# A change to a kernel

A Trainium2 kernel in raw Bass. Each change is traced through the code before it is run; then its result is given, and at the end why.

## The inputs

From the reference program:

~~~python
kernel_name = 'mk_dlrm_tower_d1_rec_r8_547c8e'
~~~

The reference program's inputs, by name, type and shape:

~~~text
r_bottom_output: float32 [512, 128]
ids: int32 [512, 26]
tbl_0: float32 [125000, 128]
tbl_1: float32 [1000, 128]
tbl_2: float32 [1000, 128]
tbl_3: float32 [12500, 128]
tbl_4: float32 [1000, 128]
tbl_5: float32 [12500, 128]
tbl_6: float32 [12500, 128]
tbl_7: float32 [12500, 128]
tbl_8: float32 [1250, 128]
tbl_9: float32 [12500, 128]
tbl_10: float32 [12500, 128]
tbl_11: float32 [12500, 128]
tbl_12: float32 [1250, 128]
tbl_13: float32 [1250, 128]
tbl_14: float32 [12500, 128]
tbl_15: float32 [1250, 128]
tbl_16: float32 [1000, 128]
tbl_17: float32 [1000, 128]
tbl_18: float32 [1000, 128]
tbl_19: float32 [1250, 128]
tbl_20: float32 [1000, 128]
tbl_21: float32 [1000, 128]
tbl_22: float32 [1250, 128]
tbl_23: float32 [1250, 128]
tbl_24: float32 [1000, 128]
tbl_25: float32 [1000, 128]
W_top1: float32 [479, 512]
b_top1: float32 [512]
W_top2: float32 [512, 256]
b_top2: float32 [256]
W_top3: float32 [256, 1]
~~~

## The kernel

This version passes the check below.

~~~python
from contextlib import ExitStack
import concourse.bass as bass
from concourse import mybir
F32 = mybir.dt.float32
F32R = mybir.dt.float32r
I32 = mybir.dt.int32
ALU = mybir.AluOpType
ACT = mybir.ActivationFunctionType
B = 512
D = 128
TABLES = 26
NF = TABLES + 1
LANES = 128
TILES = B // LANES
Q = 4
QP = 32
U = LANES // Q
LOOKED_UP = [1, 2, 4, 16, 17, 18, 20, 21, 24, 25]
NL = len(LOOKED_UP)
GATHERED = [i for i in range(TABLES) if i not in LOOKED_UP]
NG = len(GATHERED)
SLOTS = [0] + [i + 1 for i in GATHERED + LOOKED_UP]
GROUP = 4
GROUPS = [range(a, min(a + GROUP, NG + 1)) for a in range(1, NG + 1, GROUP)]
TURNS = len(GROUPS)
ROWS = 1000
KP = 125
KC = ROWS // KP
HALF = KC // 2
SPREAD = 112
DELTAS = NF // 2
ZG = 9
ZC = NF // ZG
ZK = ZG * DELTAS
H1, H2 = 512, 256
M1, M2 = H1 // 128, H2 // 128
UNIT = 16
UNITS = U // UNIT
BANKS = 4
WARM_UP = 14
OH_RING = 3
HL_RING = 2
RAW_RING = 3
ID_RING = 4
def slot_of(j):
    return 1 + NG + j
def work_order():
    order = []
    behind = {1: (0, 0), 2: (0, 1), 3: (0, 2), 4: (0, 3), 6: (1, 0), 7: (1, 1), 8: (1, 2)}
    for j in range(NL):
        order += [("compare", j, 0), ("look", j, 0)]
        if j in behind:
            order.append(("turn", *behind[j]))
    order += [("gram", 0, 0), ("turn", 1, 3), ("gram", 0, 1), ("gram", 1, 0), ("turn", 2, 0), ("pairs", 0, 0),
              ("gram", 1, 1), ("l1", 0, 0), ("l1", 0, 1), ("turn", 2, 1), ("turn", 2, 2), ("l2", 0, 0), ("l2", 0, 1),
              ("pairs", 1, 0), ("turn", 2, 3), ("l3", 0, 0), ("gram", 2, 0), ("turn", 3, 0), ("gram", 2, 1),
              ("l1", 1, 0), ("l1", 1, 1), ("turn", 3, 1), ("pairs", 2, 0), ("l2", 1, 0), ("l2", 1, 1),
              ("turn", 3, 2), ("l3", 1, 0), ("turn", 3, 3), ("gram", 3, 0), ("gram", 3, 1),
              ("l1", 2, 0), ("l1", 2, 1), ("pairs", 3, 0), ("l2", 2, 0), ("l2", 2, 1), ("l1", 3, 0), ("l1", 3, 1),
              ("l3", 2, 0), ("l2", 3, 0), ("l2", 3, 1), ("l3", 3, 0)]
    return order
ORDER = work_order()
USES = [use for use in ORDER if use[0] not in ("compare", "gram")]
def bank(step, i, part=0):
    return USES.index((step, i, part)) % BANKS
def turn_count(t, g):
    return TURNS * t + g + 1
def tower(nc, bottom, ids, ids_t, tables, w1, b1, w2, b2, w3, out):
    ctx = ExitStack()
    with ctx:
        def sb(name, shape, dt=F32):
            return ctx.enter_context(nc.sbuf_tensor(name, shape, dt))
        def sem(name):
            return ctx.enter_context(nc.semaphore(name))
        ids_sb = sb("ids_sb", [128, TILES * TABLES], I32)
        bot = sb("bot", [128, B])
        rows = sb("rows", [128, TILES, NG, D])
        emb = sb("emb", [128, TILES, LANES, QP])
        gram = sb("gram", [128, 2, NF, U])
        pairs = sb("pairs", [128, NF - 1 + DELTAS, QP])
        z = sb("z", [128, NF * DELTAS])
        zt = sb("zt", [ZK, 2, ZC, LANES])
        h1 = sb("h1", [128, 2, M1, LANES])
        h2 = sb("h2", [128, 2, M2, LANES])
        y = sb("y", [1, B])
        raw = sb("raw", [KP, RAW_RING, KC * D])
        hi = sb("hi", [KP, HL_RING, KC * D], F32R)
        lo = sb("lo", [KP, HL_RING, KC * D], F32R)
        ids_b = sb("ids_b", [128, ID_RING, B], I32)
        onehot = sb("onehot", [KP, OH_RING, HALF, B], F32R)
        row_i = sb("row_i", [KP, KC], I32)
        row_f = sb("row_f", [KP, KC])
        ident = sb("ident", [128, 128])
        w1z = sb("w1z", [ZK, ZC, H1])
        w1b = sb("w1b", [128, H1])
        w2_sb = sb("w2_sb", [128, M1, H2])
        w3_sb = sb("w3_sb", [128, M2])
        b1_sb = sb("b1_sb", [128, M1])
        b2_sb = sb("b2_sb", [128, M2])
        ring = ctx.enter_context(nc.psum_tensor("ring", [128, BANKS, 512], F32))
        gps = ctx.enter_context(nc.psum_tensor("gps", [128, 2 * UNITS, 512], F32))
        ids_in = sem("ids_in")
        bot_in = sem("bot_in")
        w_in = sem("w_in")
        first_raw_in = sem("first_raw_in")
        raw_in = [sem(f"raw_in{k}") for k in range(RAW_RING)]
        idb_in = [sem(f"idb_in{k}") for k in range(ID_RING)]
        rows_in = [[sem(f"rows_in{t}_{g}") for g in range(TURNS)] for t in range(TILES)]
        out_done = sem("out_done")
        ident_set = sem("ident_set")
        ones_set = sem("ones_set")
        pad_set = sem("pad_set")
        row_set = sem("row_set")
        row_ready = sem("row_ready")
        hi_ready = sem("hi_ready")
        lo_ready = sem("lo_ready")
        oh_ready = sem("oh_ready")
        oh_used = sem("oh_used")
        turned = sem("turned")
        emb_look = sem("emb_look")
        emb_bot = sem("emb_bot")
        emb_turned = sem("emb_turned")
        gram_done = sem("gram_done")
        cut_act = sem("cut_act")
        cut_dve = sem("cut_dve")
        pairs_ready = sem("pairs_ready")
        z_ready = sem("z_ready")
        pairs_done = sem("pairs_done")
        zt_ready = sem("zt_ready")
        l1_done = sem("l1_done")
        h1_act = sem("h1_act")
        h1_dve = sem("h1_dve")
        l2_done = sem("l2_done")
        h2_act = sem("h2_act")
        h2_dve = sem("h2_dve")
        l3_done = sem("l3_done")
        y_ready = sem("y_ready")
        block = ctx.enter_context(nc.Block())
        @block.sync
        def _(sp):
            def load_ids(j):
                if j >= ID_RING:
                    sp.wait_ge(oh_ready, 2 * (j - ID_RING + 1))
                sp.dma_start(ids_b[:, j % ID_RING, :],
                             ids_t[j:j + 1, :].broadcast_to([128, B])).then_inc(idb_in[j % ID_RING], 16)
            def load_rows(j, c0, c1, landed):
                table = tables[LOOKED_UP[j]].rearrange("(p k) d -> p (k d)", k=KC)
                for p0, p1 in ((0, SPREAD), (SPREAD, KP)):
                    sp.dma_start(raw[p0:p1, j % RAW_RING, c0 * D:c1 * D],
                                 table[p0:p1, c0 * D:c1 * D]).then_inc(landed, 16)
            load_ids(0)
            load_rows(0, 0, HALF, first_raw_in)
            load_rows(0, HALF, KC, raw_in[0])
            for j in range(1, NL):
                load_ids(j)
                if j >= RAW_RING:
                    sp.wait_ge(lo_ready, 2 * (j - RAW_RING + 1))
                load_rows(j, 0, KC, raw_in[j % RAW_RING])
                if j == NL // 2:
                    sp.dma_start(bot[:], bottom).then_inc(bot_in, 16)
            sp.dma_start(w1z[:], w1[0:ZC * ZK, :].rearrange("(c k) n -> k c n", c=ZC)).then_inc(w_in, 16)
            sp.dma_start(w1b[:], w1[ZC * ZK:, :]).then_inc(w_in, 16)
            sp.dma_start(w2_sb[:], w2.rearrange("(c k) n -> k c n", c=M1)).then_inc(w_in, 16)
            sp.dma_start(w3_sb[:], w3).then_inc(w_in, 16)
            sp.dma_start(b1_sb[:], b1).then_inc(w_in, 16)
            sp.dma_start(b2_sb[:], b2).then_inc(w_in, 16)
            for t in range(TILES):
                sp.wait_ge(y_ready, t + 1)
                sp.dma_start(out[t * LANES:(t + 1) * LANES, :].rearrange("b o -> o b"),
                             y[:, t * LANES:(t + 1) * LANES]).then_inc(out_done, 16)
            sp.wait_ge(out_done, 16 * TILES)
        @block.gpsimd
        def _(pool):
            nc.gpsimd.iota(row_i[:], pattern=[[1, KC]], base=0, channel_multiplier=KC).then_inc(row_set, 1)
            pool.wait_ge(ones_set, 1)
            nc.gpsimd.affine_select(out=ident[:], in_=ident[:], compare_op=ALU.is_equal, fill=0.0, base=0,
                                    pattern=[[-1, 128]], channel_multiplier=1).then_inc(ident_set, 1)
            pool.wait_ge(ids_in, 16)
            for t in range(TILES):
                for g, slots in enumerate(GROUPS):
                    for slot in slots:
                        table = GATHERED[slot - 1]
                        col = t * TABLES + table
                        nc.gpsimd.indirect_dma_start(
                            out=rows[:, t, slot - 1, :], out_offset=None, in_=tables[table],
                            in_offset=bass.IndirectOffsetOnAxis(ap=ids_sb[:, col:col + 1], axis=0),
                        ).then_inc(rows_in[t][g], 16)
        @block.scalar
        def _(act):
            def split(j):
                if j >= HL_RING:
                    act.wait_ge(oh_used, 2 * (j - HL_RING + 1))
                if j == 0:
                    act.wait_ge(first_raw_in, 32)
                    nc.scalar.copy(hi[:, 0, 0:HALF * D], raw[:, 0, 0:HALF * D]).then_inc(hi_ready, 1)
                    act.wait_ge(raw_in[0], 32)
                    nc.scalar.copy(hi[:, 0, HALF * D:], raw[:, 0, HALF * D:]).then_inc(hi_ready, 1)
                    return
                act.wait_ge(raw_in[j % RAW_RING], 32 * (j // RAW_RING + 1))
                nc.scalar.copy(hi[:, j % HL_RING, :], raw[:, j % RAW_RING, :]).then_inc(hi_ready, 2)
            act.dma_start(ids_sb[:], ids).then_inc(ids_in, 16)
            for step, t, part in ORDER:
                if step == "compare":
                    if t == 0:
                        for j in range(HL_RING):
                            split(j)
                elif step == "look":
                    if t + HL_RING < NL:
                        split(t + HL_RING)
                    act.wait_ge(oh_used, 2 * (t + 1))
                    nc.scalar.copy(emb[:, :, :, slot_of(t)],
                                   ring[:, bank(step, t), :].rearrange("d (t p) -> d t p", t=TILES)
                                   ).then_inc(emb_look, 1)
                    if t == NL - 2:
                        act.wait_ge(bot_in, 16)
                        nc.scalar.copy(emb[:, :, :, 0].rearrange("d t (u q) -> d t q u", q=Q),
                                       bot[:].rearrange("d (t q u) -> d t q u", t=TILES, q=Q)).then_inc(emb_bot, 1)
                elif step == "turn":
                    act.wait_ge(turned, turn_count(t, part))
                    b = bank(step, t, part)
                    slots = GROUPS[part]
                    n = len(slots)
                    nc.scalar.copy(emb[:, t, :, slots[0]:slots[0] + n].rearrange("d p f -> d f p"),
                                   ring[:, b, 0:n * LANES].rearrange("d (f p) -> d f p", f=n)
                                   ).then_inc(emb_turned, 1)
                elif step == "gram":
                    if part == 1:
                        continue
                    if t >= 2:
                        act.wait_ge(pairs_ready, 2 * (t - 1))
                    act.wait_ge(gram_done, t * UNITS + 1)
                    nc.scalar.copy(gram[:, t % 2, :, 0:UNIT].rearrange("p g u -> p u g"),
                                   gps[:, t % 2 * UNITS, 0:UNIT * NF].rearrange("p (u g) -> p u g", g=NF)
                                   ).then_inc(cut_act, 1)
                elif step == "pairs":
                    if t >= 2:
                        act.wait_ge(l1_done, 2 * (t - 1))
                    act.wait_ge(pairs_done, t + 1)
                    b = bank(step, t)
                    nc.scalar.copy(zt[:, t % 2, :, :], ring[0:ZK, b, 0:ZC * LANES].rearrange("k (c p) -> k c p", c=ZC)
                                   ).then_inc(zt_ready, 1)
                elif step == "l1":
                    if t == 0:
                        act.wait_ge(w_in, 16 * 6)
                    if t >= 2:
                        act.wait_ge(l2_done, M2 * (t - 1))
                    if part == 0:
                        continue
                    b = bank(step, t, 1)
                    act.wait_ge(l1_done, 2 * t + 2)
                    for n in range(M1 // 2):
                        m = M1 // 2 + n
                        nc.scalar.activation(h1[:, t % 2, m, :], ring[:, b, n * LANES:(n + 1) * LANES], ACT.Relu,
                                             bias=b1_sb[:, m:m + 1]).then_inc(h1_act, 1)
                elif step == "l2":
                    if t >= 2:
                        act.wait_ge(l3_done, t - 1)
                    if part == 1:
                        continue
                    b = bank(step, t, 0)
                    act.wait_ge(l2_done, M2 * t + 1)
                    nc.scalar.activation(h2[:, t % 2, 0, :], ring[:, b, 0:LANES], ACT.Relu,
                                         bias=b2_sb[:, 0:1]).then_inc(h2_act, 1)
                elif step == "l3":
                    b = bank(step, t)
                    act.wait_ge(l3_done, t + 1)
                    nc.scalar.copy(y[0:1, t * LANES:(t + 1) * LANES], ring[0:1, b, 0:LANES]).then_inc(y_ready, 1)
        @block.vector
        def _(dve):
            nc.vector.memset(ident[:], 1.0).then_inc(ones_set, 1)
            dve.wait_ge(row_set, 1)
            nc.vector.tensor_copy(row_f[:], row_i[:]).then_inc(row_ready, 1)
            nc.vector.memset(emb[:, :, :, NF:QP], 0.0).then_inc(pad_set, 1)
            dve.wait_ge(row_ready, 1)
            for step, t, part in ORDER:
                if step == "compare":
                    dve.wait_ge(idb_in[t % ID_RING], 16 * (t // ID_RING + 1))
                    for half in range(2):
                        n = 2 * t + half
                        if n >= OH_RING:
                            dve.wait_ge(oh_used, n - OH_RING + 1)
                        for k in range(HALF):
                            c = half * HALF + k
                            ins = nc.vector.tensor_scalar(onehot[:, n % OH_RING, k, :], ids_b[0:KP, t % ID_RING, :],
                                                          row_f[:, c:c + 1], None, ALU.is_equal)
                        ins.then_inc(oh_ready, 1)
                        if half == 0 or t == 0:
                            start, end = (half * HALF * D, (half + 1) * HALF * D) if t == 0 else (0, KC * D)
                            dve.wait_ge(hi_ready, 2 * t + (half + 1 if t == 0 else 2))
                            if t >= HL_RING:
                                dve.wait_ge(oh_used, 2 * (t - HL_RING + 1))
                            nc.vector.tensor_tensor(lo[:, t % HL_RING, start:end], raw[:, t % RAW_RING, start:end],
                                                    hi[:, t % HL_RING, start:end].bitcast(F32),
                                                    ALU.subtract).then_inc(lo_ready, 1 if t == 0 else 2)
                elif step == "gram":
                    if t >= 2:
                        dve.wait_ge(pairs_ready, 2 * (t - 1))
                    if part == 0:
                        continue
                    dve.wait_ge(gram_done, t * UNITS + 2)
                    nc.vector.tensor_copy(gram[:, t % 2, :, UNIT:2 * UNIT].rearrange("p g u -> p u g"),
                                          gps[:, t % 2 * UNITS + 1, 0:UNIT * NF].rearrange("p (u g) -> p u g", g=NF)
                                          ).then_inc(cut_dve, 1)
                    dve.wait_ge(cut_dve, t + 1)
                    dve.wait_ge(cut_act, t + 1)
                    if t:
                        dve.wait_ge(z_ready, t)
                    nc.vector.transpose(pairs[:, 0:NF - 1, :], gram[:, t % 2, 1:NF, :]).then_inc(pairs_ready, 1)
                    nc.vector.transpose(pairs[:, NF - 1:, :], gram[:, t % 2, 0:DELTAS, :]).then_inc(pairs_ready, 1)
                    dve.wait_ge(pairs_ready, 2 * (t + 1))
                    if t:
                        dve.wait_ge(pairs_done, t)
                    start = pairs[:, 0, 0:1]
                    picked = bass.AP(start.tensor, start.offset, [list(start.ap[0]), [QP + 1, NF], [QP, DELTAS]])
                    nc.vector.tensor_copy(z[:].rearrange("p (g e) -> p g e", g=NF), picked).then_inc(z_ready, 1)
                elif step == "l1":
                    if t == 0:
                        dve.wait_ge(w_in, 16 * 6)
                    if t >= 2:
                        dve.wait_ge(l2_done, M2 * (t - 1))
                    if part == 1:
                        continue
                    b = bank(step, t, 0)
                    dve.wait_ge(l1_done, 2 * t + 1)
                    for m in range(M1 // 2):
                        nc.vector.tensor_scalar(h1[:, t % 2, m, :], ring[:, b, m * LANES:(m + 1) * LANES],
                                                b1_sb[:, m:m + 1], 0.0, ALU.add, ALU.max).then_inc(h1_dve, 1)
                elif step == "l2":
                    if t >= 2:
                        dve.wait_ge(l3_done, t - 1)
                    if part == 0:
                        continue
                    b = bank(step, t, 1)
                    dve.wait_ge(l2_done, M2 * t + 2)
                    nc.vector.tensor_scalar(h2[:, t % 2, 1, :], ring[:, b, 0:LANES],
                                            b2_sb[:, 1:2], 0.0, ALU.add, ALU.max).then_inc(h2_dve, 1)
        @block.tensor
        def _(pe):
            def wait_emptied(step, t, part=0):
                n = USES.index((step, t, part))
                if n < BANKS:
                    return
                was, i, g = USES[n - BANKS]
                if was == "look":
                    pe.wait_ge(emb_look, i + 1)
                elif was == "turn":
                    pe.wait_ge(emb_turned, turn_count(i, g))
                elif was == "pairs":
                    pe.wait_ge(zt_ready, i + 1)
                elif was == "l1":
                    pe.wait_ge(h1_act if g else h1_dve, M1 // 2 * (i + 1))
                elif was == "l2":
                    pe.wait_ge(h2_dve if g else h2_act, i + 1)
                elif was == "l3":
                    pe.wait_ge(y_ready, i + 1)
            pe.wait_ge(ident_set, 1)
            for n in range(WARM_UP):
                nc.tensor.matmul(gps[:, 0, 0:LANES], ident[:], ident[:], start=True, stop=True)
            for step, t, part in ORDER:
                b = bank(step, t, part) if step not in ("gram", "compare") else None
                if step == "look":
                    wait_emptied(step, t)
                    for half in range(2):
                        n = 2 * t + half
                        pe.wait_ge(oh_ready, n + 1)
                        pe.wait_ge(hi_ready, n + 1)
                        for part_of in (hi, lo):
                            if part_of is lo:
                                pe.wait_ge(lo_ready, n + 1)
                            for k in range(HALF):
                                c = HALF * half + k
                                mm = nc.tensor.matmul(ring[:, b, :], part_of[:, t % HL_RING, c * D:(c + 1) * D],
                                                      onehot[:, n % OH_RING, k, :],
                                                      start=(c == 0 and part_of is hi),
                                                      stop=(c == KC - 1 and part_of is lo))
                        mm.then_inc(oh_used, 1)
                elif step == "turn":
                    wait_emptied(step, t, part)
                    slots = GROUPS[part]
                    pe.wait_ge(rows_in[t][part], 16 * len(slots))
                    for n, slot in enumerate(slots):
                        mm = nc.tensor.transpose(ring[:, b, n * LANES:(n + 1) * LANES], rows[:, t, slot - 1, :],
                                                 ident[:])
                    mm.then_inc(turned, 1)
                elif step == "gram":
                    if t == 0:
                        pe.wait_ge(emb_bot, 1)
                        pe.wait_ge(emb_look, NL)
                        pe.wait_ge(pad_set, 1)
                    pe.wait_ge(emb_turned, turn_count(t, TURNS - 1))
                    if t >= 2:
                        pe.wait_ge(cut_dve if part else cut_act, t - 1)
                    for k in range(UNIT):
                        for q in range(Q):
                            one = emb[:, t, Q * (UNIT * part + k) + q, :]
                            mm = nc.tensor.matmul(gps[QP * q:QP * q + QP, t % 2 * UNITS + part, k * NF:(k + 1) * NF],
                                                  one, one[:, 0:NF], start=True, stop=True)
                    mm.then_inc(gram_done, 1)
                elif step == "pairs":
                    wait_emptied(step, t)
                    pe.wait_ge(z_ready, t + 1)
                    for c in range(ZC):
                        mm = nc.tensor.transpose(ring[0:ZK, b, c * LANES:(c + 1) * LANES],
                                                 z[:, c * ZK:(c + 1) * ZK], ident[:])
                    mm.then_inc(pairs_done, 1)
                elif step == "l1":
                    if t == 0:
                        pe.wait_ge(w_in, 16 * 6)
                    wait_emptied(step, t, part)
                    for n in range(M1 // 2):
                        m = part * M1 // 2 + n
                        o = ring[:, b, n * LANES:(n + 1) * LANES]
                        nc.tensor.matmul(o, w1b[:, m * 128:(m + 1) * 128], bot[:, t * LANES:(t + 1) * LANES],
                                         start=True, stop=False)
                        if n == 0:
                            pe.wait_ge(zt_ready, t + 1)
                        for c in range(ZC):
                            mm = nc.tensor.matmul(o, w1z[:, c, m * 128:(m + 1) * 128], zt[:, t % 2, c, :],
                                                  start=False, stop=(c == ZC - 1))
                    mm.then_inc(l1_done, 1)
                elif step == "l2":
                    wait_emptied(step, t, part)
                    for k in range(M1):
                        half, n = divmod(k, M1 // 2)
                        if part == 0:
                            pe.wait_ge(h1_act if half else h1_dve, M1 // 2 * t + n + 1)
                        mm = nc.tensor.matmul(ring[:, b, 0:LANES], w2_sb[:, k, part * 128:(part + 1) * 128],
                                              h1[:, t % 2, k, :], start=(k == 0), stop=(k == M1 - 1))
                    mm.then_inc(l2_done, 1)
                elif step == "l3":
                    wait_emptied(step, t)
                    for k in range(M2):
                        pe.wait_ge(h2_dve if k % 2 else h2_act, t + 1)
                        mm = nc.tensor.matmul(ring[0:1, b, 0:LANES], w3_sb[:, k:k + 1], h2[:, t % 2, k, :],
                                              start=(k == 0), stop=(k == M2 - 1))
                    mm.then_inc(l3_done, 1)
def pair_rows():
    rows = []
    for g in range(NF):
        for delta in range(1, DELTAS + 1):
            i, j = sorted((SLOTS[g], SLOTS[(g + delta) % NF]))
            rows.append(i * (2 * NF - i - 1) // 2 + j - i - 1)
    return rows
def kernel(**inputs):
    import numpy as np
    import concourse.bacc as bacc
    from concourse.bass_utils import run_bass_kernel_spmd
    nc = bacc.Bacc("TRN2", target_bir_lowering=False, num_devices=1)
    arrays = {}
    def given(name, array):
        array = np.ascontiguousarray(array)
        arrays[name] = array
        return nc.dram_tensor(name, array.shape, mybir.dt.from_np(array.dtype), kind="ExternalInput").ap()
    w1 = np.asarray(inputs["W_top1"])
    order = pair_rows() + list(range(NF * DELTAS, w1.shape[0]))
    ids = np.asarray(inputs["ids"]).reshape(TILES, Q, U, TABLES).transpose(0, 2, 1, 3).reshape(TILES, LANES, TABLES)
    bottom_d = given("bottom_t", np.asarray(inputs["r_bottom_output"]).T)
    ids_d = given("ids", ids.transpose(1, 0, 2).reshape(LANES, TILES * TABLES))
    ids_t_d = given("ids_t", ids.reshape(B, TABLES).T[LOOKED_UP])
    tables_d = [given(f"tbl_{i}", inputs[f"tbl_{i}"]) for i in range(TABLES)]
    w1_d = given("w1", w1[order])
    b1_d = given("b1", np.asarray(inputs["b_top1"]).reshape(M1, 128).T)
    w2_d = given("w2", inputs["W_top2"])
    b2_d = given("b2", np.asarray(inputs["b_top2"]).reshape(M2, 128).T)
    w3_d = given("w3", np.asarray(inputs["W_top3"]).reshape(M2, 128).T)
    out_d = nc.dram_tensor("out", (B, 1), F32, kind="ExternalOutput").ap()
    tower(nc, bottom_d, ids_d, ids_t_d, tables_d, w1_d, b1_d, w2_d, b2_d, w3_d, out_d)
    return run_bass_kernel_spmd(nc, [arrays], core_ids=[0]).results[0]["out"]
~~~

## The check

Each version is built for the chip and then run in the instruction-level simulator with its race detector on. The run must end, and the outputs must be finite and agree with the reference within bounds. A version can fail by a data race, a semaphore race, a deadlock, NaN or inf, wrong values, a read of memory that it has not written, or a refusal by the build. The simulator fills memory that was never written with NaN and refuses most reads of bytes that still belong to an earlier tile. The race detector takes semaphore waits and drains, with what follows from them, as order. Queue order serves between TensorE's matmuls and transposes, except in the row-tile case below; on another engine it does not order a compute instruction's write after an earlier compute instruction's read, whatever the distance. It also counts as data races, when nothing orders them, two engines on one PSUM bank and 32-partition quadrant, reads included; two matmuls from different row tiles of one tiling mode into one bank and quadrant; and two Pool instructions in which different Q7 cores both read or both write the same 16 partitions, the cores being counted from each operand's start partition. A wait on an engine's compute instruction covers its earlier compute instructions. Most reads of SBUF or PSUM bytes last written under another tensor's name are refused, padding included.

## Change 1, to the kernel above

~~~diff
--- before.py
+++ after.py
@@ -38,26 +38,30 @@
 UNITS = U // UNIT
 BANKS = 4
 WARM_UP = 14
-OH_RING = 3
+OH_RING = 4
 HL_RING = 2
 RAW_RING = 3
-ID_RING = 4
+ROW_RING = 3
+BY_DVE = HALF - 1
 def slot_of(j):
     return 1 + NG + j
 def work_order():
     order = []
-    behind = {1: (0, 0), 2: (0, 1), 3: (0, 2), 4: (0, 3), 6: (1, 0), 7: (1, 1), 8: (1, 2)}
+    behind = {1: (0, 0), 2: (0, 1), 3: (0, 2), 4: (0, 3), 5: (1, 0), 6: (1, 1), 7: (1, 2), 8: (1, 3), 9: (2, 0)}
+    order += [("compare", 0, 0)]
     for j in range(NL):
-        order += [("compare", j, 0), ("look", j, 0)]
+        if j + 1 < NL:
+            order.append(("compare", j + 1, 0))
+        order.append(("look", j, 0))
         if j in behind:
             order.append(("turn", *behind[j]))
-    order += [("gram", 0, 0), ("turn", 1, 3), ("gram", 0, 1), ("gram", 1, 0), ("turn", 2, 0), ("pairs", 0, 0),
-              ("gram", 1, 1), ("l1", 0, 0), ("l1", 0, 1), ("turn", 2, 1), ("turn", 2, 2), ("l2", 0, 0), ("l2", 0, 1),
-              ("pairs", 1, 0), ("turn", 2, 3), ("l3", 0, 0), ("gram", 2, 0), ("turn", 3, 0), ("gram", 2, 1),
-              ("l1", 1, 0), ("l1", 1, 1), ("turn", 3, 1), ("pairs", 2, 0), ("l2", 1, 0), ("l2", 1, 1),
-              ("turn", 3, 2), ("l3", 1, 0), ("turn", 3, 3), ("gram", 3, 0), ("gram", 3, 1),
-              ("l1", 2, 0), ("l1", 2, 1), ("pairs", 3, 0), ("l2", 2, 0), ("l2", 2, 1), ("l1", 3, 0), ("l1", 3, 1),
-              ("l3", 2, 0), ("l2", 3, 0), ("l2", 3, 1), ("l3", 3, 0)]
+    order += [("gram", 0, 0), ("gram", 0, 1), ("turn", 2, 1), ("gram", 1, 0), ("pairs", 0, 0),
+              ("gram", 1, 1), ("l1", 0, 0), ("l1", 0, 1), ("turn", 2, 2), ("l2", 0, 0), ("l2", 0, 1),
+              ("pairs", 1, 0), ("turn", 2, 3), ("l3", 0, 0), ("l1", 1, 0), ("gram", 2, 0), ("gram", 2, 1),
+              ("l1", 1, 1), ("turn", 3, 0), ("pairs", 2, 0), ("l2", 1, 0), ("l2", 1, 1), ("turn", 3, 1),
+              ("l1", 2, 0), ("l1", 2, 1), ("l3", 1, 0), ("turn", 3, 2), ("l2", 2, 0), ("l2", 2, 1),
+              ("turn", 3, 3), ("gram", 3, 0), ("gram", 3, 1), ("l3", 2, 0), ("pairs", 3, 0),
+              ("l1", 3, 0), ("l1", 3, 1), ("l2", 3, 0), ("l2", 3, 1), ("l3", 3, 0)]
     return order
 ORDER = work_order()
 USES = [use for use in ORDER if use[0] not in ("compare", "gram")]
@@ -74,7 +78,7 @@
             return ctx.enter_context(nc.semaphore(name))
         ids_sb = sb("ids_sb", [128, TILES * TABLES], I32)
         bot = sb("bot", [128, B])
-        rows = sb("rows", [128, TILES, NG, D])
+        rows = sb("rows", [128, ROW_RING, NG, D])
         emb = sb("emb", [128, TILES, LANES, QP])
         gram = sb("gram", [128, 2, NF, U])
         pairs = sb("pairs", [128, NF - 1 + DELTAS, QP])
@@ -86,10 +90,14 @@
         raw = sb("raw", [KP, RAW_RING, KC * D])
         hi = sb("hi", [KP, HL_RING, KC * D], F32R)
         lo = sb("lo", [KP, HL_RING, KC * D], F32R)
-        ids_b = sb("ids_b", [128, ID_RING, B], I32)
+        idt_i = sb("idt_i", [NL, B], I32)
+        idt = sb("idt", [NL, B], F32R)
+        pick_row = sb("pick_row", [NL, NL, 128], F32R)
+        far = sb("far", [KP, 2, B])
         onehot = sb("onehot", [KP, OH_RING, HALF, B], F32R)
         row_i = sb("row_i", [KP, KC], I32)
         row_f = sb("row_f", [KP, KC])
+        neg_row = sb("neg_row", [KP, KC])
         ident = sb("ident", [128, 128])
         w1z = sb("w1z", [ZK, ZC, H1])
         w1b = sb("w1b", [128, H1])
@@ -104,7 +112,7 @@
         w_in = sem("w_in")
         first_raw_in = sem("first_raw_in")
         raw_in = [sem(f"raw_in{k}") for k in range(RAW_RING)]
-        idb_in = [sem(f"idb_in{k}") for k in range(ID_RING)]
+        idt_in = sem("idt_in")
         rows_in = [[sem(f"rows_in{t}_{g}") for g in range(TURNS)] for t in range(TILES)]
         out_done = sem("out_done")
         ident_set = sem("ident_set")
@@ -114,7 +122,12 @@
         row_ready = sem("row_ready")
         hi_ready = sem("hi_ready")
         lo_ready = sem("lo_ready")
-        oh_ready = sem("oh_ready")
+        idt_ready = sem("idt_ready")
+        pick_ready = sem("pick_ready")
+        ids_spread = sem("ids_spread")
+        far_ready = sem("far_ready")
+        oh_dve = sem("oh_dve")
+        oh_act = sem("oh_act")
         oh_used = sem("oh_used")
         turned = sem("turned")
         emb_look = sem("emb_look")
@@ -138,21 +151,15 @@
         block = ctx.enter_context(nc.Block())
         @block.sync
         def _(sp):
-            def load_ids(j):
-                if j >= ID_RING:
-                    sp.wait_ge(oh_ready, 2 * (j - ID_RING + 1))
-                sp.dma_start(ids_b[:, j % ID_RING, :],
-                             ids_t[j:j + 1, :].broadcast_to([128, B])).then_inc(idb_in[j % ID_RING], 16)
             def load_rows(j, c0, c1, landed):
                 table = tables[LOOKED_UP[j]].rearrange("(p k) d -> p (k d)", k=KC)
                 for p0, p1 in ((0, SPREAD), (SPREAD, KP)):
                     sp.dma_start(raw[p0:p1, j % RAW_RING, c0 * D:c1 * D],
                                  table[p0:p1, c0 * D:c1 * D]).then_inc(landed, 16)
-            load_ids(0)
+            sp.dma_start(idt_i[:], ids_t).then_inc(idt_in, 16)
             load_rows(0, 0, HALF, first_raw_in)
             load_rows(0, HALF, KC, raw_in[0])
             for j in range(1, NL):
-                load_ids(j)
                 if j >= RAW_RING:
                     sp.wait_ge(lo_ready, 2 * (j - RAW_RING + 1))
                 load_rows(j, 0, KC, raw_in[j % RAW_RING])
@@ -178,11 +185,13 @@
             pool.wait_ge(ids_in, 16)
             for t in range(TILES):
                 for g, slots in enumerate(GROUPS):
+                    if t >= ROW_RING:
+                        pool.wait_ge(turned, turn_count(t - ROW_RING, g))
                     for slot in slots:
                         table = GATHERED[slot - 1]
                         col = t * TABLES + table
                         nc.gpsimd.indirect_dma_start(
-                            out=rows[:, t, slot - 1, :], out_offset=None, in_=tables[table],
+                            out=rows[:, t % ROW_RING, slot - 1, :], out_offset=None, in_=tables[table],
                             in_offset=bass.IndirectOffsetOnAxis(ap=ids_sb[:, col:col + 1], axis=0),
                         ).then_inc(rows_in[t][g], 16)
         @block.scalar
@@ -201,16 +210,31 @@
             act.dma_start(ids_sb[:], ids).then_inc(ids_in, 16)
             for step, t, part in ORDER:
                 if step == "compare":
+                    act.wait_ge(ids_spread, t + 1)
                     if t == 0:
-                        for j in range(HL_RING):
-                            split(j)
+                        act.wait_ge(row_ready, 2)
+                    for half in range(2):
+                        c = half * HALF + BY_DVE
+                        if t:
+                            act.wait_ge(oh_act, 2 * (t - 1) + half + 1)
+                        nc.scalar.activation(far[:, half, :], gps[0:KP, t % 2, :], ACT.Abs,
+                                             bias=neg_row[:, c:c + 1]).then_inc(far_ready, 1)
+                    for half in range(2):
+                        n = 2 * t + half
+                        act.wait_ge(far_ready, n + 1)
+                        if n >= OH_RING:
+                            act.wait_ge(oh_used, n - OH_RING + 1)
+                        nc.scalar.activation(onehot[:, n % OH_RING, BY_DVE, :], far[:, half, :], ACT.Relu,
+                                             bias=1.0, scale=-1.0).then_inc(oh_act, 1)
+                    if t < HL_RING:
+                        split(t)
                 elif step == "look":
-                    if t + HL_RING < NL:
-                        split(t + HL_RING)
                     act.wait_ge(oh_used, 2 * (t + 1))
                     nc.scalar.copy(emb[:, :, :, slot_of(t)],
                                    ring[:, bank(step, t), :].rearrange("d (t p) -> d t p", t=TILES)
                                    ).then_inc(emb_look, 1)
+                    if t + HL_RING < NL:
+                        split(t + HL_RING)
                     if t == NL - 2:
                         act.wait_ge(bot_in, 16)
                         nc.scalar.copy(emb[:, :, :, 0].rearrange("d t (u q) -> d t q u", q=Q),
@@ -270,20 +294,26 @@
             nc.vector.memset(ident[:], 1.0).then_inc(ones_set, 1)
             dve.wait_ge(row_set, 1)
             nc.vector.tensor_copy(row_f[:], row_i[:]).then_inc(row_ready, 1)
+            nc.vector.tensor_scalar(neg_row[:], row_i[:], -1.0, None, ALU.mult).then_inc(row_ready, 1)
+            dve.wait_ge(ident_set, 1)
+            nc.vector.tensor_copy(pick_row[:], ident[0:NL, 0:NL].unsqueeze(2).broadcast_to([NL, NL, 128])
+                                  ).then_inc(pick_ready, 1)
             nc.vector.memset(emb[:, :, :, NF:QP], 0.0).then_inc(pad_set, 1)
-            dve.wait_ge(row_ready, 1)
+            dve.wait_ge(idt_in, 16)
+            nc.vector.tensor_copy(idt[:], idt_i[:]).then_inc(idt_ready, 1)
+            dve.wait_ge(row_ready, 2)
             for step, t, part in ORDER:
                 if step == "compare":
-                    dve.wait_ge(idb_in[t % ID_RING], 16 * (t // ID_RING + 1))
+                    dve.wait_ge(ids_spread, t + 1)
                     for half in range(2):
                         n = 2 * t + half
                         if n >= OH_RING:
                             dve.wait_ge(oh_used, n - OH_RING + 1)
-                        for k in range(HALF):
+                        for k in range(BY_DVE):
                             c = half * HALF + k
-                            ins = nc.vector.tensor_scalar(onehot[:, n % OH_RING, k, :], ids_b[0:KP, t % ID_RING, :],
+                            ins = nc.vector.tensor_scalar(onehot[:, n % OH_RING, k, :], gps[0:KP, t % 2, :],
                                                           row_f[:, c:c + 1], None, ALU.is_equal)
-                        ins.then_inc(oh_ready, 1)
+                        ins.then_inc(oh_dve, 1)
                         if half == 0 or t == 0:
                             start, end = (half * HALF * D, (half + 1) * HALF * D) if t == 0 else (0, KC * D)
                             dve.wait_ge(hi_ready, 2 * t + (half + 1 if t == 0 else 2))
@@ -358,17 +388,28 @@
                 nc.tensor.matmul(gps[:, 0, 0:LANES], ident[:], ident[:], start=True, stop=True)
             for step, t, part in ORDER:
                 b = bank(step, t, part) if step not in ("gram", "compare") else None
-                if step == "look":
+                if step == "compare":
+                    if t == 0:
+                        pe.wait_ge(pick_ready, 1)
+                        pe.wait_ge(idt_ready, 1)
+                    if t >= 2:
+                        pe.wait_ge(oh_dve, 2 * (t - 1))
+                        pe.wait_ge(far_ready, 2 * (t - 1))
+                    nc.tensor.matmul(gps[:, t % 2, :], pick_row[:, t, :], idt[:], start=True, stop=True
+                                     ).then_inc(ids_spread, 1)
+                elif step == "look":
                     wait_emptied(step, t)
                     for half in range(2):
                         n = 2 * t + half
-                        pe.wait_ge(oh_ready, n + 1)
+                        pe.wait_ge(oh_dve, n + 1)
                         pe.wait_ge(hi_ready, n + 1)
                         for part_of in (hi, lo):
                             if part_of is lo:
                                 pe.wait_ge(lo_ready, n + 1)
                             for k in range(HALF):
                                 c = HALF * half + k
+                                if part_of is hi and k == BY_DVE:
+                                    pe.wait_ge(oh_act, n + 1)
                                 mm = nc.tensor.matmul(ring[:, b, :], part_of[:, t % HL_RING, c * D:(c + 1) * D],
                                                       onehot[:, n % OH_RING, k, :],
                                                       start=(c == 0 and part_of is hi),
@@ -379,7 +420,7 @@
                     slots = GROUPS[part]
                     pe.wait_ge(rows_in[t][part], 16 * len(slots))
                     for n, slot in enumerate(slots):
-                        mm = nc.tensor.transpose(ring[:, b, n * LANES:(n + 1) * LANES], rows[:, t, slot - 1, :],
+                        mm = nc.tensor.transpose(ring[:, b, n * LANES:(n + 1) * LANES], rows[:, t % ROW_RING, slot - 1, :],
                                                  ident[:])
                     mm.then_inc(turned, 1)
                 elif step == "gram":
~~~

### Trace

1. The hunks, in order.
 - Constants: OH_RING 3→4, ID_RING removed, ROW_RING=3, BY_DVE=HALF-1=3.
 - `work_order`: compare j+1 goes ahead of look j; turns, grams and layers are reordered, which moves the `bank()` values.
 - `rows` goes from 4 to 3 slots. `ids_b` goes; `idt_i`, `idt`, `pick_row`, `far` and `neg_row` arrive.
 - Semaphores: `idb_in` and `oh_ready` go; `idt_in`, `idt_ready`, `pick_ready`, `ids_spread`, `far_ready`, `oh_dve` and `oh_act` arrive.
 - sync: one load of `idt_i` replaces ten broadcasts.
 - gpsimd: a wait on `turned`, and slot t % 3.
 - scalar: compare reads gps bank t % 2 into `far`, then writes onehot k=3; split moves after the look copy.
 - vector: setup of `neg_row`, `pick_row` and `idt`; compare reads gps bank t % 2 for k=0..2.
 - tensor: compare is a K=10 matmul into gps bank t % 2; look waits on `oh_dve` and `oh_act`; turn uses t % 3.

2. Space. NG=16, KC=8, HALF=4. Old bytes per partition: emb 65536, rows 32768, onehot 24576, raw 12288, hi and lo 16384, ids_b 8192, gram 6912, w1z 6144, pairs 4992, h1 and w2 8192, zt 3072, bot, h2, y and w1b 8192, z 1404, the rest 1024. Sum: 199676. Changes: rows -8192, ids_b -8192, idt_i and idt +4096, pick_row +5120, far +4096, onehot +8192, neg_row +32, net +5152. New total 204828 against about 208 KiB, leaving about 8,000. PSUM is unchanged at 4+4 banks. It fits.

3. Setup writers. `idt_i` is filled under `idt_in`, and DVE waits 16 before the cast. `pick_row` reads `ident` after `dve.wait_ge(ident_set, 1)`. `neg_row` reads `row_i` after `row_set`. ACT reads `neg_row` after `act.wait_ge(row_ready, 2)`; both increments come from DVE. PE waits on `pick_ready` and `idt_ready`. Every new name has a writer before its first read.

4. Operands and values of the spread. `pick_row[:, t, :]` is [10,128] with row t all ones, and `idt` is [10,512], so output partition p holds id row t everywhere. N=512 fp32 is one 2 KiB bank. Ids are below 1000; one product by 1 plus zeros stays exact if float32r holds such small integers, as it already must hold ones and split parts here. ACT computes |id - row|, then Relu(1 - that), which is 1 on a match and 0 otherwise. `neg_row[:, c]` with c = half*4+3 matches the column DVE leaves out. The values are right. PSUM reads by ACT and DVE are legal; GpSimd touches none of it.

5. Refill of gps banks. Compare 2 on PE waits `oh_dve` ≥ 2 and `far_ready` ≥ 2, which means both halves of compare 0 are read. Compare 5 waits for 8 and 8, covering compare 3. Compare 9 waits 16, covering compare 7. Warm-up into bank 0 precedes compare 0 on the same PE queue. Gram (0,0) into bank 0 waits `emb_look` ≥ 10. Look 9 required `oh_dve` 20, and the ACT copy comes after its `far` reads. Writer against reader is ordered.

6. Reader against reader on the same bank: is anything between ACT and DVE? ACT: `act.wait_ge(ids_spread, t + 1)`, then `nc.scalar.activation(far[:, half, :], gps[0:KP, t % 2, :], ...)`. DVE: `dve.wait_ge(ids_spread, t + 1)`, then `nc.vector.tensor_scalar(onehot[:, n % OH_RING, k, :], gps[0:KP, t % 2, :], ...)`. At t=0 both read bank 0, partitions 0–124, hence all four quadrants.
 ACT's extra wait is `row_ready` ≥ 2, incremented by DVE before its compare loop. DVE half 0 has n=0, below OH_RING, so its only wait is `ids_spread` ≥ 1. Its next wait, `hi_ready` ≥ 1, comes after the three half-0 compares. That wait orders ACT's far reads before DVE half 1, but not before half 0. In the other direction ACT never waits on `oh_dve`. So far(0), far(1) and DVE k=0,1,2 of half 0 are unordered.

7. Does a later trip close it? t=5 uses bank 1. ACT waits `ids_spread` ≥ 6 and `oh_act`, its own semaphore, then reads. DVE at n=10 waits `ids_spread` ≥ 6 and `oh_used` ≥ 7, which concern look 3. Neither wait says that the other engine's read of trip 5 has ended. Trip 9 has the same shape on bank 1. The Trainium skill's PSUM page says that ScalarE-read with VectorE-read on one bank × quadrant raises `PSUM_COLLISION`, and the check counts reads. Both engines are released by the same matmul, so the overlap is real and not only formal.

8. Onehot ring of 4. Compare 2 writes n=4 into slot 0: DVE and ACT both wait `oh_used` ≥ 1, the release of n=0. n=19 waits 16. On PE, k=3 is read after `oh_act` ≥ n+1 and k=0..2 after `oh_dve` ≥ n+1. ACT and DVE write different k planes. `far[:, half, :]` is overwritten at t after `oh_act` ≥ 2(t-1)+half+1, when its previous reader is done. These close.

9. Deadlock. PE runs compare 0, compare 1, look 0, compare 2, look 1. ACT runs compare 0, split 0, compare 1, split 1, look 0, split 2, compare 2. DVE compare 2 needs `hi_ready` ≥ 6, supplied by split 2 after `oh_used` ≥ 2 from look 0. Look 0 needs `lo_ready` 2 from DVE compare 0. At t=9, split 9 follows look 7, which PE issues before compare 9. In the tail, l1(3) waits `l2_done` 4 and l2(1) is earlier; l2(3) waits `l3_done` 2 and l3(1) is earlier. No cycle appears.

10. The `rows` ring. For t=3 Pool waits `turned` ≥ turn_count(0,g) = g+1, so tile 0's transpose of that group has finished before slot 0 is overwritten. Turns run in rising order in ORDER: (1,3) behind look 8, (2,0) behind look 9, then (2,1) to (3,3). `rows_in[3][g]` is separate per tile. Closed.

11. Ring banks follow `USES.index`, and `wait_emptied` takes its wait from the same list. l1(1,0) and l1(1,1) are now apart, with separate counts `h1_dve` and `h1_act`; each engine's waits in between concern earlier work. Nothing stands against it.

12. Weighing. Space, legality, values, rings and progress hold as traced. The one fault is steps 6 and 7: in each compare trip ACT and DVE read the same gps bank and quadrants after the same `ids_spread` count, with no wait between the two. It is met at the first compare, before any output exists, and on every schedule. The forecast is a PSUM bank conflict reported as a data race.

Verdict before the run: it fails with a data race (chance of passing: 4 in 100).

### Result

The version failed with a data race.

~~~text
PsumBankConflict: PSUM bank conflict (core 0): Activation READ(gps) and the earlier DVE READ(gps) both use PSUM bank 4, partitions 0-31, and nothing orders them: the earlier instruction is DVE instruction #9 and engine Activation is only synchronized with DVE instructions through #6.
Prior Instruction I-565 : DVE TensorScalarPtr out=[dt.float32r@onehot_set+1024:[[8192, 125], [1, 512]]] in=[dt.float32@gps_set:[[2048, 125], [1, 512]], dt.float32@row_f_set+2:[[8, 125], [1, 1]]] op0=AluOpType.is_equal reverse0=False op1=AluOpType.bypass reverse1=False apply_transpose=False is_tensor_scalar_addr=False is_scalar_tensor_tensor=False is_tensor_tensor_scan=False negate_second_output=False  update:S[oh_dve]++1
Current Instruction I-305 : ACT Activation wait:S[row_ready]>=2 out=[dt.float32@far_set:[[1024, 125], [1, 512]]] in=[dt.float32@gps_set:[[2048, 125], [1, 512]], dt.float32@neg_row_set+3:[[8, 125], [1, 1]], 1, 0] func=ActivationFunctionType.Abs  update:S[far_ready]++1
~~~

## Trying a fix

Steps 6 and 7 found it: I-565 is DVE's k=2 compare (`row_f_set+2`, updating `oh_dve`), I-305 is ACT's `far` read with `neg_row_set+3`, and PSUM bank 4 is gps bank 0. DVE must wait for both of ACT's reads in every trip.

~~~diff
--- before.py
+++ after.py
@@ -306,4 +306,5 @@
                 if step == "compare":
                     dve.wait_ge(ids_spread, t + 1)
+                    dve.wait_ge(far_ready, 2 * (t + 1))
                     for half in range(2):
                         n = 2 * t + half
~~~

`far_ready` at 2(t+1) means both ACT reads of trip t have ended, so every DVE compare follows them. ACT's compare t needs only looks through t-2, which need DVE compares through t-2, so no cycle forms. At t=0 ACT needs only `row_ready`, set earlier. Later increments come after the counted ones on ACT. No bytes are added. The remaining risk is a fault in the reordered tail that the early stop hid. Chance of passing: 88 in 100.

The patched version passed the check.

The pass confirms that the added `far_ready` wait cures the fault in the simulator; the patched version was not run on a chip. Within one trip it gives up the overlap of ScalarE's bank reads with VectorE's compares; reads of different trips in the two banks may still overlap. It keeps the split work.

"DVE must wait" is too strong: any order of the reads that waits enforce without a cycle serves. Making ACT wait for both DVE halves at t=0 would close a cycle, because DVE's `hi_ready` wait between the halves needs split 0, which follows compare 0 on ACT. "ACT needs only `row_ready`" is false: at t=0 it also waits for `ids_spread`. "Needs only looks through t-2" is incomplete in the same way: ACT's compare t also waits for `ids_spread` at t+1 and stands behind earlier splits and turns on its queue. None of these needs DVE's compare t, so still no cycle forms.

## Why change 1 failed

The deciding rule, stated by the check and by the Trainium skill's PSUM page, is that two engines may not read one bank and quadrant unordered. In the kernel before the change only VectorE compared, from `ids_b` in SBUF.

A chip can meet the fault: where such reads overlap in time, the page measured a collision, status 1004, with mostly wrong data. This kernel on a chip was not run.

The trace in hindsight. Step 6 decided it, and the message confirms its pair in the first compare. The recount gives 204828 bytes with about 8,000 left, `oh_used` ≥ 7 at n=10 and ≥ 16 at n=19. Step 7's later trips follow from the code, but no message shows them. Its "the overlap is real" is an inference: a common release does not fix when each engine reads, and the message reports only a missing order. The result for the failing version leaves steps 8 to 11 open. The patched version keeps those rings, that work order and those sizes, and its pass settles them in the simulator with the added wait in place.

To carry over. When a change lets two engines access one PSUM bank and quadrant, check that every such pair of accesses, reads included, is ordered. A common producer semaphore orders each reader after the write, but not the readers against each other.
